# A change to a kernel

A Trainium2 kernel in Tile for eight cores. Each change is traced through the code before it is run; then its result is given, and at the end why.

## The inputs

From the reference program:

~~~python
kernel_name = 'mk_xattn_seq_d1_seqx_r2_879c67'
_drawn_inputs = setup_float32
def setup_float32(seed: int=0):
    np.random.seed(seed)
    _w = jnp.asarray
    def _rec_inputs():
        import jax
        import jax.numpy as jnp
        _rk = jax.random.key(0)
        x = 7.22e-05 + 1 * jax.random.normal(jax.random.fold_in(_rk, 1), (32, 256, 1024), jnp.float32)
        _lenS = 256 - jax.random.randint(jax.random.fold_in(_rk, 7), (32,), 0, max(1, 256 // 4) + 1, jnp.int32)
        _lenS2 = 256 - jax.random.randint(jax.random.fold_in(_rk, 8), (32,), 0, max(1, 256 // 4) + 1, jnp.int32)
        _ctx_2048P = jax.random.normal(jax.random.fold_in(_rk, 11), (32, 16, 1024), jnp.float32)
        _ctx_2048c = jax.random.dirichlet(jax.random.fold_in(_rk, 511), 0.3 * jnp.ones((16,), jnp.float32), (32, 256))
        _ctx_2048t = jnp.einsum('bsk,bkd->bsd', _ctx_2048c, _ctx_2048P)
        _ctx_2048t = _ctx_2048t * jax.lax.rsqrt(jnp.mean(jnp.square(_ctx_2048t)) + 1e-12) * 0.953939
        ctx_2048 = 4.13588e-05 + 0.999923 * (_ctx_2048t + 0.3 * jax.random.normal(jax.random.fold_in(_rk, 611), (32, 256, 1024), jnp.float32))
        return (x, ctx_2048)
    x, ctx_2048 = _rec_inputs()
    def _L0_xattn_setup():
        import jax, jax.numpy as jnp
        import numpy as np
        B, C, N = (8, 256, 1024)
        key = jax.random.key(0)
        ks = jax.random.split(key, 7)
        s = 1.0 / np.sqrt(C)
        return {'x': jax.random.normal(ks[0], (B, C, N), dtype=jnp.float32), 'y': jax.random.normal(ks[1], (B, C, N), dtype=jnp.float32), 'w_qk': jax.random.normal(ks[2], (C, C), dtype=jnp.float32) * s, 'w_v': jax.random.normal(ks[3], (C, C), dtype=jnp.float32) * s, 'b_v': jax.random.normal(ks[4], (C,), dtype=jnp.float32) * s, 'w_t': jax.random.normal(ks[5], (C, C), dtype=jnp.float32) * s, 'b_t': jax.random.normal(ks[6], (C,), dtype=jnp.float32) * s}
    _L0_xattn_all = _L0_xattn_setup()
    _L0_xattn_in = {k: v for k, v in _L0_xattn_all.items() if k in ('w_qk', 'w_v', 'b_v', 'w_t', 'b_t')}
    del _L0_xattn_all
    return {'x': x, 'ctx_2048': ctx_2048, 'L0_xattn_w_qk': _L0_xattn_in['w_qk'], 'L0_xattn_w_v': _L0_xattn_in['w_v'], 'L0_xattn_b_v': _L0_xattn_in['b_v'], 'L0_xattn_w_t': _L0_xattn_in['w_t'], 'L0_xattn_b_t': _L0_xattn_in['b_t']}
def setup_float32(seed=0):
    import zlib
    import numpy as np
    out = dict(_drawn_inputs(seed))
    spreads = {}
    factors = {}
    for name, (base, spread) in spreads.items():
        noise = np.random.default_rng([zlib.crc32(name.encode()), seed]).standard_normal(out[name].shape)
        drawn = base * np.exp(spread * noise) if base else spread * noise
        out[name] = jnp.asarray(drawn.astype(out[name].dtype))
    for name, factor in factors.items():
        out[name] = (out[name] * factor).astype(out[name].dtype)
    return out
def setup_inputs():
    return {k: jnp.asarray(v).astype(jnp.bfloat16) for k, v in setup_float32(0).items()}
~~~

## The kernel

This version passes the check below.

~~~python
import concourse.bass as bass
from concourse import mybir
from concourse.libnrt import (
    PhysicalAddress,
    get_dma_mask_from_physical,
    logical_to_physical_core_id,
)
from concourse.masks import make_identity
BF = mybir.dt.bfloat16
F32 = mybir.dt.float32
ALU = mybir.AluOpType
ACTF = mybir.ActivationFunctionType
ENG = mybir.EngineType
AX = mybir.AxisListType
NB = 4
DRAM_B = 1
NQ = 4
QW = 256
VP = 264
N_ARMS = 128
N_WARM = 4
def input_shard_spec():
    s = (("core_a", "core_b", "hbm"), None, None)
    return {"x": s, "ctx_2048": s}
def _route(arm, r):
    base = arm.logical - arm.logical % 8
    me = logical_to_physical_core_id(arm.logical, arm.node_id_4, trn_type="TRN2")
    to = logical_to_physical_core_id(base + r, arm.node_id_4, trn_type="TRN2")
    pa = PhysicalAddress.from_phys(to, node_id=arm.node_id_4)
    return pa, get_dma_mask_from_physical(me, to)
def kernel(tc, ins, outs):
    nc = tc.nc
    x, y = ins["x"], ins["ctx_2048"]
    w_qk, w_v, b_v = ins["L0_xattn_w_qk"], ins["L0_xattn_w_v"], ins["L0_xattn_b_v"]
    w_t, b_t = ins["L0_xattn_w_t"], ins["L0_xattn_b_t"]
    out = outs[0]
    with (
        tc.tile_pool(name="const", bufs=1) as cp,
        tc.tile_pool(name="big", bufs=1) as bp,
        tc.tile_pool(name="kxp", bufs=2) as kxp,
        tc.tile_pool(name="ep", bufs=18) as ep,
        tc.tile_pool(name="vp", bufs=2) as vp,
        tc.tile_pool(name="zp", bufs=6) as zp,
        tc.tile_pool(name="st", bufs=8) as st,
        tc.tile_pool(name="pe", bufs=3, space=bass.MemoryType.PSUM) as pe,
        tc.tile_pool(name="pz", bufs=1, space=bass.MemoryType.PSUM) as pz,
        tc.tile_pool(name="pm", bufs=1, space=bass.MemoryType.PSUM) as pm,
        tc.tile_pool(name="dram", bufs=1, space=bass.MemoryType.DRAM) as dp,
    ):
        land = {}
        for b in range(NB):
            for q in range(NQ):
                if b < DRAM_B:
                    land[b, q] = dp.tile([128, 7, 2, QW], BF, name=f"land{b}_{q}")
                else:
                    land[b, q] = bp.tile([128, 7, 2, QW], BF, name=f"land{b}_{q}")
        wqk = cp.tile([128, 2, 256], BF, name="wqk")
        wv = cp.tile([128, 2, 256], BF, name="wv")
        wt = cp.tile([128, 2, 256], BF, name="wt")
        bv = cp.tile([128, 2], BF, name="bv")
        btb = cp.tile([128, 256], BF, name="btb")
        xs = [bp.tile([128, 2, 1024], BF, name=f"xs{b}") for b in range(NB)]
        ys = [bp.tile([128, 2, 1024], BF, name=f"ys{b}") for b in range(NB)]
        xv = [x[b].rearrange("(k p) m -> p k m", p=128) for b in range(NB)]
        yv = [y[b].rearrange("(k p) m -> p k m", p=128) for b in range(NB)]
        nc.sync.dma_start(out=wqk[:], in_=w_qk.rearrange("(k p) c -> p k c", p=128))
        for h in range(2):
            nc.scalar.dma_start(out=xs[0][:, :, h * 512:(h + 1) * 512], in_=xv[0][:, :, h * 512:(h + 1) * 512])
        for h in range(2):
            nc.sync.dma_start(out=ys[0][:, :, h * 512:(h + 1) * 512], in_=yv[0][:, :, h * 512:(h + 1) * 512])
        warm = cp.tile([128, 512], BF, name="warm")
        nc.vector.memset(warm[:], 0.0)
        tiny = cp.tile([128, 1], F32, name="tiny")
        nc.scalar.activation(tiny[:], warm[:, 0:1], ACTF.Exp)
        nc.sync.dma_start(out=wt[:], in_=w_t.rearrange("(k p) c -> p k c", p=128))
        nc.sync.dma_start(out=wv[:], in_=w_v.rearrange("(k p) c -> p k c", p=128))
        with nc.allow_non_contiguous_dma(reason="256 bias elements"):
            nc.sync.dma_start(out=bv[:], in_=b_v.rearrange("(k p) -> p k", p=128))
        nc.sync.dma_start(out=btb[:], in_=b_t.rearrange("(o c) -> o c", o=1).to_broadcast([128, 256]))
        for b in range(1, NB):
            nc.sync.dma_start(out=xs[b][:], in_=xv[b])
            nc.sync.dma_start(out=ys[b][:], in_=yv[b])
        ident = cp.tile([128, 128], BF, name="ident")
        make_identity(nc, ident[:])
        negI = cp.tile([128, 128], BF, name="negI")
        nc.vector.tensor_scalar_mul(negI[:], ident[:], -1.0)
        bvb = cp.tile([128, 2, 128], BF, name="bvb")
        G = cp.tile([128, 2, 256], BF, name="G")
        wtT = cp.tile([128, 2, 256], BF, name="wtT")
        UT = cp.tile([128, 2, 256], BF, name="UT")
        ubn = cp.tile([128, 256], F32, name="ubn")
        cub = cp.tile([128, 256], F32, name="cub")
        with tc.manual_schedule(engines={ENG.PE}):
            wp = pe.tile([128, 1024], F32, name="e")
            for _ in range(N_WARM):
                nc.tensor.matmul(wp[:, 0:512], lhsT=warm[:, 0:128], rhs=warm[:], start=True, stop=True)
            g0 = pm.tile([128, 256], F32, name="mm")
            g1 = pz.tile([128, 256], F32, name="z")
            for ct, g in enumerate((g0, g1)):
                for k in range(2):
                    nc.tensor.matmul(g[:], lhsT=wqk[:, k, ct * 128:(ct + 1) * 128], rhs=wqk[:, k],
                                     start=k == 0, stop=k == 1)
            nc.scalar.copy(G[:, 0], g0[:])
            nc.vector.tensor_copy(G[:, 1], g1[:])
            kx = {}
            def project_k(b, ct, h, p):
                for k in range(2):
                    nc.tensor.matmul(p, lhsT=G[:, k, ct * 128:(ct + 1) * 128],
                                     rhs=xs[b][:, k, h * 512:(h + 1) * 512], start=k == 0, stop=k == 1)
            def project_k_first():
                kx[0] = kxp.tile([128, 2, 1024], BF, name="kx")
                for h in range(2):
                    p = pe.tile([128, 2, 512], F32, name="e")
                    for ct in range(2):
                        project_k(0, ct, h, p[:, ct])
                    nc.scalar.copy(kx[0][:, 0, h * 512:(h + 1) * 512], p[:, 0])
                    nc.vector.tensor_copy(kx[0][:, 1, h * 512:(h + 1) * 512], p[:, 1])
            def project_k_part(b, ct, h):
                if ct == 0 and h == 0:
                    kx[b] = kxp.tile([128, 2, 1024], BF, name="kx")
                p = pm.tile([128, 512], F32, name="mm")
                project_k(b, ct, h, p[:])
                nc.scalar.copy(kx[b][:, ct, h * 512:(h + 1) * 512], p[:])
            def weights_t():
                tp = pz.tile([128, 2, 2, 128], BF, name="z")
                for k in range(2):
                    for c in range(2):
                        nc.tensor.transpose(tp[:, c, k], wt[:, k, c * 128:(c + 1) * 128], ident[:])
                nc.vector.tensor_copy(wtT[:], tp[:].rearrange("p a b c -> p a (b c)"))
                for k in range(2):
                    nc.vector.tensor_copy(bvb[:, k], bv[:, k:k + 1].to_broadcast([128, 128]))
            def weights_u():
                u = pm.tile([128, 2, 256], F32, name="mm")
                for ct in range(2):
                    for k in range(2):
                        nc.tensor.matmul(u[:, ct], lhsT=wv[:, k, ct * 128:(ct + 1) * 128], rhs=wtT[:, k],
                                         start=k == 0, stop=k == 1)
                nc.scalar.copy(UT[:], u[:])
            def weights_b():
                ub = pm.tile([128, 256], F32, name="mm")
                for k in range(2):
                    nc.tensor.matmul(ub[:], lhsT=bvb[:, k], rhs=wtT[:, k], start=k == 0, stop=k == 1)
                nc.vector.tensor_scalar_mul(ubn[:], ub[:], -1e-7)
                nc.vector.tensor_tensor(out=cub[:], in0=ub[:], in1=btb[:], op=ALU.subtract)
            E, rs, vs, zt, res = {}, {}, {}, {}, {}
            def energy(b, i):
                e = pe.tile([128, 1024], F32, name="e")
                for h in range(2):
                    for k in range(2):
                        nc.tensor.matmul(e[:, h * 512:(h + 1) * 512], lhsT=ys[b][:, k, i * 128:(i + 1) * 128],
                                         rhs=kx[b][:, k, h * 512:(h + 1) * 512], start=k == 0, stop=k == 1)
                nm = st.tile([128, 1], F32, name="nm")
                nc.vector.tensor_reduce(nm[:], e[:], axis=AX.X, op=ALU.max, negate=True)
                et = ep.tile([128, 1024], BF, name="E")
                s = st.tile([128, 1], F32, name="s")
                nc.scalar.activation(et[:], e[:], ACTF.Exp, bias=nm[:], accum_out=s[:])
                E[b, i] = et
                r = st.tile([128, 1], F32, name="r")
                nc.vector.reciprocal(r[:], s[:])
                rs[b, i] = r
            def project_v(b, i):
                if i == 0:
                    vs[b] = vp.tile([128, 8, VP], BF, name="vs")
                p = pm.tile([128, 256], F32, name="mm")
                for k in range(2):
                    nc.tensor.matmul(p[:], lhsT=xs[b][:, k, i * 128:(i + 1) * 128], rhs=UT[:, k],
                                     start=k == 0, stop=k == 1)
                nc.scalar.activation(vs[b][:, i, 0:256], p[:], ACTF.Copy, scale=rs[b, i][:])
                nc.vector.tensor_copy(vs[b][:, i, 256:257], rs[b, i][:])
            def attend(b, i):
                if b < NB - 1:
                    z = pz.tile([128, 257], F32, name="z")
                else:
                    z = pe.tile([128, 1024], F32, name="e")
                for n in range(8):
                    nc.tensor.matmul(z[:, 0:257], lhsT=E[b, n][:, i * 128:(i + 1) * 128], rhs=vs[b][:, n, 0:257],
                                     start=n == 0, stop=n == 7)
                rc = st.tile([128, 1], F32, name="rc")
                c = st.tile([128, 1], F32, name="c")
                nc.vector.tensor_scalar_add(c[:], z[:, 256:257], 1e-7)
                nc.vector.reciprocal(rc[:], c[:])
                d = st.tile([128, 256], F32, name="d")
                nc.vector.scalar_tensor_tensor(out=d[:], in0=ubn[:], scalar=rc[:], in1=cub[:],
                                               op0=ALU.mult, op1=ALU.add)
                t = zp.tile([128, 256], BF, name="zt")
                nc.vector.scalar_tensor_tensor(out=t[:], in0=z[:, 0:256], scalar=rc[:], in1=d[:],
                                               op0=ALU.mult, op1=ALU.add)
                zt[b, i] = t
            def final(b, q):
                f = pm.tile([128, 2, QW], F32, name="mm")
                ms = slice(q * QW, (q + 1) * QW)
                for ot in range(2):
                    osl = slice(ot * 128, (ot + 1) * 128)
                    for k in range(2):
                        nc.tensor.matmul(f[:, ot], lhsT=wtT[:, k, osl], rhs=xs[b][:, k, ms],
                                         start=k == 0, stop=False)
                    for j in range(2):
                        nc.tensor.matmul(f[:, ot, j * 128:(j + 1) * 128], lhsT=zt[b, 2 * q + j][:, osl],
                                         rhs=negI[:], start=False, stop=j == 1)
                res[b, q] = bp.tile([128, 2, QW], BF, name=f"res{b}_{q}")
                nc.vector.scalar_tensor_tensor(out=res[b, q][:], in0=f[:], scalar=0.0,
                                               in1=xs[b][:, :, ms], op0=ALU.max, op1=ALU.add)
            project_k_first()
            for s in range(8 * NB + 11):
                b, i = divmod(s, 8)
                if b < NB:
                    energy(b, i)
                if s == 0:
                    weights_t()
                    weights_u()
                    weights_b()
                if 1 <= s <= 8 * NB:
                    project_v(*divmod(s - 1, 8))
                if s >= 9 and s - 9 < 8 * NB:
                    attend(*divmod(s - 9, 8))
                if b + 1 < NB and 4 <= i:
                    project_k_part(b + 1, i % 2, (i - 4) // 2)
                q = s - 9 - 1
                if q >= 0 and q % 2 == 1 and q < 8 * NB:
                    final(q // 8, (q % 8) // 2)
        chunks = [(b, q) for b in range(NB) for q in range(NQ)]
        allands = [land[c][:] for c in chunks]
        dst = out.rearrange("(r b) (k p) m -> b p r k m", b=NB, p=128)
        with tc.collective(replica_groups=[list(range(8))], shared_outs=allands, sems=len(chunks)) as cc:
            for arm in tc.SwitchCoreId([ENG.Pool, ENG.SP], n=N_ARMS):
                me = arm.logical % 8
                if me:
                    pa, mask = _route(arm, 0)
                    for j, (b, q) in enumerate(chunks):
                        cc.remote_dma(land[b, q][:, me - 1], res[b, q][:],
                                      remote_sem=cc.sems[j], pid=pa.pnc,
                                      routing_id=pa.rid, dma_engine_mask=mask)
                else:
                    cc.wait_entry_barrier(synchronizes=allands)
                    inc = 0
                    for r in range(1, 8):
                        base = arm.logical
                        me_p = logical_to_physical_core_id(base + r, arm.node_id_4, trn_type="TRN2")
                        to_p = logical_to_physical_core_id(base, arm.node_id_4, trn_type="TRN2")
                        inc += bin(get_dma_mask_from_physical(me_p, to_p)).count("1")
                    for j, (b, q) in enumerate(chunks):
                        ms = slice(q * QW, (q + 1) * QW)
                        nc.sync.dma_start(out=dst[b, :, 0, :, ms], in_=res[b, q][:])
                        cc.wait_inc(cc.sems[j], inc, acquire=[land[b, q][:]])
                        for k in range(2):
                            nc.sync.dma_start(out=dst[b, :, 1:8, k, ms], in_=land[b, q][:, :, k])
~~~

## The check

Each version is built for the chip and then run in the instruction-level simulator with its race detector on. The run must end, and the outputs must be finite and agree with the reference within bounds. A version can fail by a data race, a semaphore race, a deadlock, NaN or inf, wrong values, a read of memory that it has not written, or a refusal by the build. The simulator fills memory that was never written with NaN and refuses most reads of bytes that still belong to an earlier tile. Tile gives a tile its slot at its first write; tiles of one tag take their slots in the order in which the code first writes them, while other ready work may be reordered; a deadlock over slots is found when the kernel is built. The race detector takes semaphore waits and drains, with what follows from them, as order. Queue order serves between TensorE's matmuls and transposes, except in the row-tile case below; on another engine it does not order a compute instruction's write after an earlier compute instruction's read, whatever the distance. It also counts as data races, when nothing orders them, two engines on one PSUM bank and 32-partition quadrant, reads included; two matmuls from different row tiles of one tiling mode into one bank and quadrant; and two Pool instructions in which different Q7 cores both read or both write the same 16 partitions, the cores being counted from each operand's start partition. A wait on an engine's compute instruction covers its earlier compute instructions. Most reads of SBUF or PSUM bytes last written under another tensor's name are refused, padding included.

## Change 1, to the kernel above

~~~diff
--- before.py
+++ after.py
@@ -68,12 +68,8 @@
             nc.scalar.dma_start(out=xs[0][:, :, h * 512:(h + 1) * 512], in_=xv[0][:, :, h * 512:(h + 1) * 512])
         for h in range(2):
             nc.sync.dma_start(out=ys[0][:, :, h * 512:(h + 1) * 512], in_=yv[0][:, :, h * 512:(h + 1) * 512])
-        warm = cp.tile([128, 512], BF, name="warm")
-        nc.vector.memset(warm[:], 0.0)
-        tiny = cp.tile([128, 1], F32, name="tiny")
-        nc.scalar.activation(tiny[:], warm[:, 0:1], ACTF.Exp)
-        nc.sync.dma_start(out=wt[:], in_=w_t.rearrange("(k p) c -> p k c", p=128))
-        nc.sync.dma_start(out=wv[:], in_=w_v.rearrange("(k p) c -> p k c", p=128))
+        for t, w in ((wt, w_t), (wv, w_v)):
+            nc.sync.dma_start(out=t[:], in_=w.rearrange("(k p) c -> p k c", p=128))
         with nc.allow_non_contiguous_dma(reason="256 bias elements"):
             nc.sync.dma_start(out=bv[:], in_=b_v.rearrange("(k p) -> p k", p=128))
         nc.sync.dma_start(out=btb[:], in_=b_t.rearrange("(o c) -> o c", o=1).to_broadcast([128, 256]))
@@ -82,15 +78,89 @@
             nc.sync.dma_start(out=ys[b][:], in_=yv[b])
         ident = cp.tile([128, 128], BF, name="ident")
         make_identity(nc, ident[:])
+        warm = cp.tile([128, 512], BF, name="warm")
+        tiny = cp.tile([128, 1], F32, name="tiny")
         negI = cp.tile([128, 128], BF, name="negI")
-        nc.vector.tensor_scalar_mul(negI[:], ident[:], -1.0)
         bvb = cp.tile([128, 2, 128], BF, name="bvb")
         G = cp.tile([128, 2, 256], BF, name="G")
         wtT = cp.tile([128, 2, 256], BF, name="wtT")
         UT = cp.tile([128, 2, 256], BF, name="UT")
         ubn = cp.tile([128, 256], F32, name="ubn")
         cub = cp.tile([128, 256], F32, name="cub")
-        with tc.manual_schedule(engines={ENG.PE}):
+        kx, E, rs, vs, zt, res = {}, {}, {}, {}, {}, {}
+        late = []
+        def flush():
+            for fn in late:
+                fn()
+            late.clear()
+        def project_k(b, ct, h, p):
+            for k in range(2):
+                nc.tensor.matmul(p, lhsT=G[:, k, ct * 128:(ct + 1) * 128],
+                                 rhs=xs[b][:, k, h * 512:(h + 1) * 512], start=k == 0, stop=k == 1)
+        def energy(b, i):
+            e = pe.tile([128, 1024], F32, name="e")
+            for h in range(2):
+                for k in range(2):
+                    nc.tensor.matmul(e[:, h * 512:(h + 1) * 512], lhsT=ys[b][:, k, i * 128:(i + 1) * 128],
+                                     rhs=kx[b][:, k, h * 512:(h + 1) * 512], start=k == 0, stop=k == 1)
+            return e
+        def softmax(b, i, e):
+            nm = st.tile([128, 1], F32, name="nm")
+            nc.vector.tensor_reduce(nm[:], e[:], axis=AX.X, op=ALU.max, negate=True)
+            et = ep.tile([128, 1024], BF, name="E")
+            s = st.tile([128, 1], F32, name="s")
+            nc.scalar.activation(et[:], e[:], ACTF.Exp, bias=nm[:], accum_out=s[:])
+            E[b, i] = et
+            rs[b, i] = s
+        def row_weight(b, i):
+            if i == 0:
+                vs[b] = vp.tile([128, 8, VP], BF, name="vs")
+            r = st.tile([128, 1], F32, name="r")
+            nc.vector.reciprocal(r[:], rs[b, i][:])
+            nc.vector.tensor_copy(vs[b][:, i, 256:257], r[:])
+            rs[b, i] = r
+        def project_v(b, i, p):
+            for k in range(2):
+                nc.tensor.matmul(p, lhsT=xs[b][:, k, i * 128:(i + 1) * 128], rhs=UT[:, k],
+                                 start=k == 0, stop=k == 1)
+            return lambda: nc.scalar.activation(vs[b][:, i, 0:256], p, ACTF.Copy, scale=rs[b, i][:])
+        def attend(b, i):
+            if b < NB - 1:
+                z = pz.tile([128, 257], F32, name="z")
+            else:
+                z = pe.tile([128, 1024], F32, name="e")
+            for n in range(8):
+                nc.tensor.matmul(z[:, 0:257], lhsT=E[b, n][:, i * 128:(i + 1) * 128], rhs=vs[b][:, n, 0:257],
+                                 start=n == 0, stop=n == 7)
+            c = st.tile([128, 1], F32, name="c")
+            nc.vector.tensor_scalar_add(c[:], z[:, 256:257], 1e-7)
+            rc = st.tile([128, 1], F32, name="rc")
+            nc.vector.reciprocal(rc[:], c[:])
+            d = st.tile([128, 256], F32, name="d")
+            nc.vector.scalar_tensor_tensor(out=d[:], in0=ubn[:], scalar=rc[:], in1=cub[:],
+                                           op0=ALU.mult, op1=ALU.add)
+            t = zp.tile([128, 256], BF, name="zt")
+            nc.vector.scalar_tensor_tensor(out=t[:], in0=z[:, 0:256], scalar=rc[:], in1=d[:],
+                                           op0=ALU.mult, op1=ALU.add)
+            zt[b, i] = t
+        def final(b, q):
+            f = pm.tile([128, 2, QW], F32, name="mm")
+            ms = slice(q * QW, (q + 1) * QW)
+            for ot in range(2):
+                osl = slice(ot * 128, (ot + 1) * 128)
+                for k in range(2):
+                    nc.tensor.matmul(f[:, ot], lhsT=wtT[:, k, osl], rhs=xs[b][:, k, ms],
+                                     start=k == 0, stop=False)
+                for j in range(2):
+                    nc.tensor.matmul(f[:, ot, j * 128:(j + 1) * 128], lhsT=zt[b, 2 * q + j][:, osl],
+                                     rhs=negI[:], start=False, stop=j == 1)
+            res[b, q] = bp.tile([128, 2, QW], BF, name=f"res{b}_{q}")
+            late.append(lambda: nc.vector.scalar_tensor_tensor(
+                out=res[b, q][:], in0=f[:], scalar=0.0, in1=xs[b][:, :, ms], op0=ALU.max, op1=ALU.add))
+        with tc.manual_schedule(engines={ENG.PE, ENG.DVE, ENG.Activation}):
+            nc.vector.memset(warm[:], 0.0)
+            nc.scalar.activation(tiny[:], warm[:, 0:1], ACTF.Exp)
+            nc.vector.tensor_scalar_mul(negI[:], ident[:], -1.0)
             wp = pe.tile([128, 1024], F32, name="e")
             for _ in range(N_WARM):
                 nc.tensor.matmul(wp[:, 0:512], lhsT=warm[:, 0:128], rhs=warm[:], start=True, stop=True)
@@ -102,122 +172,69 @@
                                      start=k == 0, stop=k == 1)
             nc.scalar.copy(G[:, 0], g0[:])
             nc.vector.tensor_copy(G[:, 1], g1[:])
-            kx = {}
-            def project_k(b, ct, h, p):
-                for k in range(2):
-                    nc.tensor.matmul(p, lhsT=G[:, k, ct * 128:(ct + 1) * 128],
-                                     rhs=xs[b][:, k, h * 512:(h + 1) * 512], start=k == 0, stop=k == 1)
-            def project_k_first():
-                kx[0] = kxp.tile([128, 2, 1024], BF, name="kx")
-                for h in range(2):
-                    p = pe.tile([128, 2, 512], F32, name="e")
-                    for ct in range(2):
-                        project_k(0, ct, h, p[:, ct])
-                    nc.scalar.copy(kx[0][:, 0, h * 512:(h + 1) * 512], p[:, 0])
-                    nc.vector.tensor_copy(kx[0][:, 1, h * 512:(h + 1) * 512], p[:, 1])
-            def project_k_part(b, ct, h):
-                if ct == 0 and h == 0:
-                    kx[b] = kxp.tile([128, 2, 1024], BF, name="kx")
-                p = pm.tile([128, 512], F32, name="mm")
-                project_k(b, ct, h, p[:])
-                nc.scalar.copy(kx[b][:, ct, h * 512:(h + 1) * 512], p[:])
-            def weights_t():
-                tp = pz.tile([128, 2, 2, 128], BF, name="z")
-                for k in range(2):
-                    for c in range(2):
-                        nc.tensor.transpose(tp[:, c, k], wt[:, k, c * 128:(c + 1) * 128], ident[:])
-                nc.vector.tensor_copy(wtT[:], tp[:].rearrange("p a b c -> p a (b c)"))
-                for k in range(2):
-                    nc.vector.tensor_copy(bvb[:, k], bv[:, k:k + 1].to_broadcast([128, 128]))
-            def weights_u():
-                u = pm.tile([128, 2, 256], F32, name="mm")
+            kx[0] = kxp.tile([128, 2, 1024], BF, name="kx")
+            for h in range(2):
+                p = pe.tile([128, 2, 512], F32, name="e")
+                hs = slice(h * 512, (h + 1) * 512)
                 for ct in range(2):
-                    for k in range(2):
-                        nc.tensor.matmul(u[:, ct], lhsT=wv[:, k, ct * 128:(ct + 1) * 128], rhs=wtT[:, k],
-                                         start=k == 0, stop=k == 1)
-                nc.scalar.copy(UT[:], u[:])
-            def weights_b():
-                ub = pm.tile([128, 256], F32, name="mm")
-                for k in range(2):
-                    nc.tensor.matmul(ub[:], lhsT=bvb[:, k], rhs=wtT[:, k], start=k == 0, stop=k == 1)
-                nc.vector.tensor_scalar_mul(ubn[:], ub[:], -1e-7)
-                nc.vector.tensor_tensor(out=cub[:], in0=ub[:], in1=btb[:], op=ALU.subtract)
-            E, rs, vs, zt, res = {}, {}, {}, {}, {}
-            def energy(b, i):
-                e = pe.tile([128, 1024], F32, name="e")
-                for h in range(2):
-                    for k in range(2):
-                        nc.tensor.matmul(e[:, h * 512:(h + 1) * 512], lhsT=ys[b][:, k, i * 128:(i + 1) * 128],
-                                         rhs=kx[b][:, k, h * 512:(h + 1) * 512], start=k == 0, stop=k == 1)
-                nm = st.tile([128, 1], F32, name="nm")
-                nc.vector.tensor_reduce(nm[:], e[:], axis=AX.X, op=ALU.max, negate=True)
-                et = ep.tile([128, 1024], BF, name="E")
-                s = st.tile([128, 1], F32, name="s")
-                nc.scalar.activation(et[:], e[:], ACTF.Exp, bias=nm[:], accum_out=s[:])
-                E[b, i] = et
-                r = st.tile([128, 1], F32, name="r")
-                nc.vector.reciprocal(r[:], s[:])
-                rs[b, i] = r
-            def project_v(b, i):
-                if i == 0:
-                    vs[b] = vp.tile([128, 8, VP], BF, name="vs")
-                p = pm.tile([128, 256], F32, name="mm")
-                for k in range(2):
-                    nc.tensor.matmul(p[:], lhsT=xs[b][:, k, i * 128:(i + 1) * 128], rhs=UT[:, k],
-                                     start=k == 0, stop=k == 1)
-                nc.scalar.activation(vs[b][:, i, 0:256], p[:], ACTF.Copy, scale=rs[b, i][:])
-                nc.vector.tensor_copy(vs[b][:, i, 256:257], rs[b, i][:])
-            def attend(b, i):
-                if b < NB - 1:
-                    z = pz.tile([128, 257], F32, name="z")
-                else:
-                    z = pe.tile([128, 1024], F32, name="e")
-                for n in range(8):
-                    nc.tensor.matmul(z[:, 0:257], lhsT=E[b, n][:, i * 128:(i + 1) * 128], rhs=vs[b][:, n, 0:257],
-                                     start=n == 0, stop=n == 7)
-                rc = st.tile([128, 1], F32, name="rc")
-                c = st.tile([128, 1], F32, name="c")
-                nc.vector.tensor_scalar_add(c[:], z[:, 256:257], 1e-7)
-                nc.vector.reciprocal(rc[:], c[:])
-                d = st.tile([128, 256], F32, name="d")
-                nc.vector.scalar_tensor_tensor(out=d[:], in0=ubn[:], scalar=rc[:], in1=cub[:],
-                                               op0=ALU.mult, op1=ALU.add)
-                t = zp.tile([128, 256], BF, name="zt")
-                nc.vector.scalar_tensor_tensor(out=t[:], in0=z[:, 0:256], scalar=rc[:], in1=d[:],
-                                               op0=ALU.mult, op1=ALU.add)
-                zt[b, i] = t
-            def final(b, q):
-                f = pm.tile([128, 2, QW], F32, name="mm")
-                ms = slice(q * QW, (q + 1) * QW)
-                for ot in range(2):
-                    osl = slice(ot * 128, (ot + 1) * 128)
-                    for k in range(2):
-                        nc.tensor.matmul(f[:, ot], lhsT=wtT[:, k, osl], rhs=xs[b][:, k, ms],
-                                         start=k == 0, stop=False)
-                    for j in range(2):
-                        nc.tensor.matmul(f[:, ot, j * 128:(j + 1) * 128], lhsT=zt[b, 2 * q + j][:, osl],
-                                         rhs=negI[:], start=False, stop=j == 1)
-                res[b, q] = bp.tile([128, 2, QW], BF, name=f"res{b}_{q}")
-                nc.vector.scalar_tensor_tensor(out=res[b, q][:], in0=f[:], scalar=0.0,
-                                               in1=xs[b][:, :, ms], op0=ALU.max, op1=ALU.add)
-            project_k_first()
+                    project_k(0, ct, h, p[:, ct])
+                nc.scalar.copy(kx[0][:, 0, hs], p[:, 0])
+                nc.vector.tensor_copy(kx[0][:, 1, hs], p[:, 1])
             for s in range(8 * NB + 11):
                 b, i = divmod(s, 8)
                 if b < NB:
-                    energy(b, i)
+                    e = energy(b, i)
                 if s == 0:
-                    weights_t()
-                    weights_u()
-                    weights_b()
+                    tp = pz.tile([128, 2, 2, 128], BF, name="z")
+                    for k in range(2):
+                        for c in range(2):
+                            nc.tensor.transpose(tp[:, c, k], wt[:, k, c * 128:(c + 1) * 128], ident[:])
+                if s == 1:
+                    u = pm.tile([128, 2, 256], F32, name="mm")
+                    for ct in range(2):
+                        for k in range(2):
+                            nc.tensor.matmul(u[:, ct], lhsT=wv[:, k, ct * 128:(ct + 1) * 128], rhs=wtT[:, k],
+                                             start=k == 0, stop=k == 1)
+                    nc.scalar.copy(UT[:], u[:])
+                    ub = pz.tile([128, 256], F32, name="z")
+                    for k in range(2):
+                        nc.tensor.matmul(ub[:], lhsT=bvb[:, k], rhs=wtT[:, k], start=k == 0, stop=k == 1)
+                lag = 2 if s < 8 else 1
+                flush()
                 if 1 <= s <= 8 * NB:
-                    project_v(*divmod(s - 1, 8))
+                    row_weight(*divmod(s - 1, 8))
+                if lag <= s <= 8 * NB:
+                    vn = [s - lag] if s != 8 else [s - 2, s - 1]
+                    for v, pool in zip(vn, (pm, pz)):
+                        p = pool.tile([128, 256], F32, name="mm" if pool is pm else "z")
+                        project_v(v // 8, v % 8, p[:])()
+                if b < NB:
+                    softmax(b, i, e)
+                if s == 0:
+                    nc.vector.tensor_copy(wtT[:], tp[:].rearrange("p a b c -> p a (b c)"))
+                    for k in range(2):
+                        nc.vector.tensor_copy(bvb[:, k], bv[:, k:k + 1].to_broadcast([128, 128]))
+                if s == 1:
+                    nc.vector.tensor_scalar_mul(ubn[:], ub[:], -1e-7)
+                    nc.vector.tensor_tensor(out=cub[:], in0=ub[:], in1=btb[:], op=ALU.subtract)
                 if s >= 9 and s - 9 < 8 * NB:
                     attend(*divmod(s - 9, 8))
                 if b + 1 < NB and 4 <= i:
-                    project_k_part(b + 1, i % 2, (i - 4) // 2)
+                    ct, h = i % 2, (i - 4) // 2
+                    if i == 4:
+                        kx[b + 1] = kxp.tile([128, 2, 1024], BF, name="kx")
+                    if b == 0:
+                        p = pz.tile([128, 512], F32, name="z")
+                        cp_ = nc.vector.tensor_copy
+                    else:
+                        p = pm.tile([128, 512], F32, name="mm")
+                        cp_ = nc.scalar.copy
+                    project_k(b + 1, ct, h, p[:])
+                    late.append(lambda o=kx[b + 1][:, ct, h * 512:(h + 1) * 512], p=p, cp_=cp_: cp_(o, p[:]))
                 q = s - 9 - 1
                 if q >= 0 and q % 2 == 1 and q < 8 * NB:
                     final(q // 8, (q % 8) // 2)
+            flush()
         chunks = [(b, q) for b in range(NB) for q in range(NQ)]
         allands = [land[c][:] for c in chunks]
         dst = out.rearrange("(r b) (k p) m -> b p r k m", b=NB, p=128)
~~~

### Trace

1. The diff, hunk by hunk.
 - Load hunk: the `warm`/`tiny` allocations and first writes move down; the `wt`, `wv` loads fold into a loop.
 - Helper hunk: `late` and `flush()` appear. `energy` is split from `softmax`, which stores `s` in `rs`; `row_weight` makes `r` and column 256 of `vs`; `project_v` returns its evacuation; `final` defers its own. Tags touched include `e`, `E`, `nm`, `s`, `r`, `vs`, `z`, `mm`, `zt`.
 - `tc.manual_schedule` now names PE, DVE and Activation.
 - Loop hunk: `weights_t/u/b` are inlined over s=0 and s=1, `ub` moves to `pz`, V projection lags by 2 for s<8, the K projection uses `pz` for b=0, and its copy into `kx[b+1]` is deferred through `late`. A last `flush()` follows the loop.

2. Loads. The loop copies `w_t` into `wt` and `w_v` into `wv` with the same view and shapes. `warm` is zeroed before `tiny` reads it and before the warm matmuls. `ident` is built outside the block, before `negI` reads it. Nothing is read early here.

3. PSUM space. `pe` has three tiles of 4096 bytes, six banks; `pz` and `pm` have one bank each. `ub` takes 1024 bytes, the K piece 2048 and `tp` 1024. The total is eight banks, as before.

4. Weights. At s=0 the transposes fill `tp`, and DVE copies `wtT` and `bvb` after softmax(0,0). At s=1 `u` and `ub` read `wtT` and `bvb`, both written earlier in the code. `ub` reuses the `z` slot after the `wtT` copy of `tp`. `UT` is written at s=1 and first read at s=2. `ubn` and `cub` are written at s=1 and first read at s=9. This order closes.

5. Does the lag drop a V tile? s=2..7 give v=0..5; s=8 gives `[6, 7]` in `pm` and `pz`; s=9..32 give v=8..31. All 32 appear once. `row_weight` for v=7 runs at s=8 before `project_v`, so `rs` holds the reciprocal by then. `attend(0,0)` at s=9 finds all eight slices of `vs[0]`. At s=17 `vs[2]` takes the slot of `vs[0]`, last read by `attend(0,7)` at s=16.

6. Do the lambdas bind late? `project_v(...)()` is called at once. `final` has its own local `b`, `q`, `f` and `ms`. The K copy binds `o`, `p` and `cp_` as defaults. The bindings hold.

7. Can `mm` with one slot deadlock? At s=13, b=1: `p` in `pm` is filled, its `nc.scalar.copy` is deferred, and `final(0,1)` then wants the same slot for `f`. The PE waits for that copy. On Activation the copy stands behind exp(1,5), whose energy matmuls precede `final` on the PE; it is the first Activation work of the next flush. It depends only on the earlier K matmuls. With order kept per engine no cycle forms. Whether `manual_schedule` over three engines adds cross-engine order is not printed, so no finding rests on it.

8. Other rings. `E` has 18 slots; tile 18 is written at s=18, after tile 0's last read at s=16. `zt` needs three live tiles of six. `r` is written at v+1 and read by v+2, against a reuse distance of 8. The last `final`, q=31, is at s=41, and its evacuation is flushed at s=42.

9. When does the deferred K copy reach `kx[b+1]`? The lines are `late.append(lambda o=kx[b + 1][:, ct, h * 512:(h + 1) * 512], ...)`, with `ct, h = i % 2, (i - 4) // 2`. For b=0:
 - s=4: (0,0), flushed at s=5.
 - s=5: (1,0), flushed at s=6.
 - s=6: (0,1), flushed at s=7.
 - s=7: (1,1), flushed at s=8.

10. What does s=8 do before its flush? `divmod(8, 8)` is (1, 0). The body starts with `e = energy(b, i)`, and `flush()` comes after that and after `lag = ...`. `energy(1, 0)` issues matmuls with `rhs=kx[b][:, k, h * 512:(h + 1) * 512]` for every k and h, so k=1, h=1 reads `kx[1][:, 1, 512:1024]`. That is exactly the quarter still waiting in `late`.

11. Could a dependency put the copy first? Tile derives its dependencies from the accesses as the code issues them. At the read, that quarter of `kx[1]` has no writer. The copy, issued later, becomes a write after a read and waits for the matmul. So the matmul cannot slip behind it. The old `project_k_part` copied at once inside s=7, so its writer existed before `energy(1,0)`; that ordering went with the deferral.

12. What bytes lie there? `kxp` has two slots. `kx[0]` took one, and `kx[1]` takes the other at its first write at s=5. Only three quarters have been written by s=8, and no earlier tile held that slot. The read meets never-written memory, NaN-filled. At s=16 `kx[2]` sits in the slot of `kx[0]`, so its missing quarter would be an earlier tile's bytes, the same fault again.

13. Weighing. The read of `kx[1][:, 1, 512:1024]` in `energy(1, 0)` before its only write is certain on every schedule and is met at s=8. The NaN it would carry into `e` and the exponentials is its consequence. The `mm` slot wait of step 7 is only a possibility under unseen scheduling rules. The forecast is a failure by reading memory that was never written, with NaN as the neighbouring way it could be reported.

Verdict before the run: it reads memory that it has not written, or goes out of bounds (chance of passing: 3 in 100).

### Result

The version deadlocked.

~~~text
concourse.bass_interp.DeadlockException: Deadlock detected!
Tile mm_677 (needed by I-678, InstMatmult from kernel.py::152) is waiting for a slot of tag 'mm' (without tag= or offset=, a tile's tag is its name) of pool 'pm' (bufs=1); all of that tag's slots are held by mm_674.
If the tiles on a line above must be live at the same time, raise bufs= for their tag or give some of them another tag.
Core 0, ins I-679, InstMatmult from kernel.py::152 deadlocked waiting for instruction I-678, InstMatmult from kernel.py::152 to start in instruction I-679
Core 0, ins I-680, InstMatmult from kernel.py::155 deadlocked waiting for instruction I-679, InstMatmult from kernel.py::152 to start in instruction I-680
Core 0, ins I-681, InstMatmult from kernel.py::155 deadlocked waiting for instruction I-679, InstMatmult from kernel.py::152 to start in instruction I-681
Core 0, ins I-681, InstMatmult from kernel.py::155 deadlocked waiting for instruction I-680, InstMatmult from kernel.py::155 to start in instruction I-681
Core 0, ins I-682, InstMatmult from kernel.py::152 deadlocked waiting for instruction I-680, InstMatmult from kernel.py::155 to start in instruction I-682
Core 0, ins I-682, InstMatmult from kernel.py::152 deadlocked waiting for instruction I-679, InstMatmult from kernel.py::152 to start in instruction I-682
Core 0, ins I-682, InstMatmult from kernel.py::152 deadlocked waiting for instruction I-681, InstMatmult from kernel.py::155 to start in instruction I-682
Core 0, ins I-683, InstMatmult from kernel.py::152 deadlocked waiting for instruction I-679, InstMatmult from kernels/tile_own_9
~~~

## Trying a fix

The message says `mm_677`, needed by matmul I-678, waits for the one `mm` slot of `pm`, held by `mm_674`. Line 152 is the first matmul of `final`. The meeting that sticks is s=15: the K piece (1, 1) for `kx[2]` fills `p`, its copy goes to `late`, then `final(0, 2)` writes `f`. The freeing copy comes in code only at s=16, after `energy(2, 0)`. Step 7 looked at s=13, where the copy can run ahead; this copy cannot, since it must wait for `energy(2, 0)`, which reads the quarter it writes and stands behind `final(0, 2)` on the PE. `late.append(lambda o=kx[b + 1]...` set this off. Steps 9 to 12 hold too: the quarter (1, 1) is copied after `energy(b + 1, 0)` reads it. A repair must place the copy before `final` at odd `i` for b above 0, and before the next batch at i=7. Flushing there keeps every other deferral.

~~~diff
--- before.py
+++ after.py
@@ -232,4 +232,6 @@
                     project_k(b + 1, ct, h, p[:])
                     late.append(lambda o=kx[b + 1][:, ct, h * 512:(h + 1) * 512], p=p, cp_=cp_: cp_(o, p[:]))
+                    if i == 7 or (b and ct):
+                        flush()
                 q = s - 9 - 1
                 if q >= 0 and q % 2 == 1 and q < 8 * NB:
~~~

At each added flush `late` holds only the K copy just appended, so `p` is emptied before `f` is written, and all four quarters of `kx[b + 1]` are written before `energy(b + 1, 0)`. Copies left deferred at i=4 and i=6, and at i=5 for b=0, are flushed before the next use of their slot. No tile is added, so PSUM stays at eight banks. The remaining risk is a slot wait or race that the build had not reached; the recount of the rings shows none. Chance of passing: 88 in 100.

The patched version passed the check.

The run confirms that the patched version builds and passes; it was not run on a chip. The patch cures the fault and gives up the deferral of five of the twelve K copies. "A repair must place the copy before `final` at odd `i`" is too strict: at i=5 the copy can run before `final` as it stands, and a piece in `pz`, as for b=0, would also free `mm`. No run tested the i=7 flush alone for the `kx` read.

## Why change 1 failed

A slot is freed only after all accessors of its tile. An accessor that the code places after the first write of the tile that takes the slot again (with `bufs=1`, the next tile of the tag) therefore makes a wait with no end, if it depends on that write or on work that the kept order of an engine puts behind it. The slot wait is from the message; that the copy of quarter (1, 1) waits for `energy(2, 0)`, which stands behind `final(0, 2)` in the PE's order, follows from the code. The original `project_k_part` copied at once, which emptied the slot and wrote each quarter of `kx` before any read.

On a chip. The build stops while the instructions are being ordered, so no program exists and nothing reaches a chip.

The trace in hindsight. Step 7 stopped at the pair at s=13 and did not look at the one at s=15: "It depends only on the earlier K matmuls. With order kept per engine no cycle forms." That holds at s=13, but the copy deferred at s=15 also waits for `energy(2, 0)`, which reads the quarter it writes and stands behind `final(0, 2)` on the PE. With `bufs=1`, that wait was enough to make a slot deadlock the leading risk. Step 13 ranked the `mm` slot wait below the `kx` read.

Step 13 also misordered the stages. A slot deadlock is found at build, before any simulated read, so "certain on every schedule" at s=8 could not be met first.

The read of steps 9 to 12 stands in the printed failing code but no run reached it; for `kx[2]` the same order makes the copy wait for `energy(2, 0)` and so closes the deadlock. The patched version lacks it: at i=7 the last quarter is copied in the same step, before the next step's `energy(b + 1, 0)`.

To carry over. When an evacuation is deferred into a list inside a manually scheduled block, check for each tag that the flush stands in the code before the first write of the tile that needs the slot again; with `bufs=1` that is the next tile of the tag, with more buffers a later one. Check as well that it stands before the first read of what the evacuation writes. A slot deadlock at build outranks any fault the simulator would meet.
